# A change to a kernel

A Trainium2 kernel in raw Bass. Each change is traced through the code before it is run; then its result is given, and at the end why.

## The inputs

From the reference program:

~~~python
kernel_name = 'mk_recurrent_d2_jaxref_r8_b607f4'
~~~

The reference program's inputs, by name, type and shape:

~~~text
L0_attn_x: float32 [8, 512, 128]
L0_attn_w_qkv: float32 [128, 384]
L0_attn_b_qkv: float32 [384]
L0_attn_w_proj: float32 [128, 128]
L0_attn_b_proj: float32 [128]
L0_ffn_router_w: float32 [128, 8]
L0_ffn_w1: float32 [8, 128, 352]
L0_ffn_v1: float32 [8, 128, 352]
L0_ffn_w2: float32 [8, 352, 128]
L0_ffn_bias: float32 [128]
L1_attn_Wq: float32 [128, 128]
L1_attn_Wk: float32 [128, 128]
L1_attn_Wv: float32 [128, 128]
L1_attn_Wc: float32 [128, 128]
L1_attn_Ltri: float32 [16, 8, 8]
L1_ffn_Wr: float32 [128, 8]
L1_ffn_br: float32 [8]
L1_ffn_Wi: float32 [8, 128, 512]
L1_ffn_bi: float32 [8, 512]
L1_ffn_Wg: float32 [8, 128, 512]
L1_ffn_bg: float32 [8, 512]
L1_ffn_Wo: float32 [8, 512, 128]
L1_ffn_bo: float32 [8, 128]
L1_ffn_gamma: float32 [8, 128]
L1_ffn_beta: float32 [8, 128]
~~~

## The kernel

This version passes the check below. Parts that the changes do not touch are left out, as marked.

~~~python
from contextlib import ExitStack
import concourse.bass as bass
from concourse import mybir
F32 = mybir.dt.float32
F32R = mybir.dt.float32r
BF16 = mybir.dt.bfloat16
I32 = mybir.dt.int32
U32 = mybir.dt.uint32
ALU = mybir.AluOpType
ACT = mybir.ActivationFunctionType
AX = mybir.AxisListType.X
P = 128
EXPERTS = 8
SEQS = 8
SEQ = 512
QT = SEQ // P
TOK_TILES = SEQS * QT
# ... lines 18 to 20 left out
TILE = 512
TILES = 24
CHOICES = 2 * TOK_TILES
EPS_LN = 1e-5
EPS_EXPERT = 1e-12
def build(nc, x, w_qkv, b_qkv, w_proj, b_proj, router_w, w1, v1, w2, ffn_bias,
          Wq, Wk, Wv, Wc, Ltri, Wr, br, Wi, bi, Wg, bg, Wo, bo, gamma, beta, out):
    D = x.shape[2]
    F0 = w1.shape[2]
    F1 = Wi.shape[2]
# ... lines 31 to 38 stand in the diff
            return ctx.enter_context(nc.sbuf_tensor(name, shape, dt))
        def sem(name):
            return ctx.enter_context(nc.semaphore(name))
        ps = ctx.enter_context(nc.psum_tensor("ps", [P, 8, 512], F32))
# ... lines 43 to 49 stand in the diff
        ident = sb("ident", [P, P])
        before = sb("before", [P, P], BF16)
# ... lines 52 to 61 left out
        half = sb("half", [P, TOK_TILES])
        LOQ, LOK, BQ, BK, BV, NROWS = 0, 1, 2, 6, 10, 11
        rows = sb("rows", [1, NROWS, P])
# ... lines 65 to 75 left out
        wv_hi = sb("wv_hi", [P, D], F32R)
# ... lines 77 to 82 stand in the diff
        w3_lo = sb("w3_lo", [P, 3, D], F32R)
        ltri = sb("ltri", [P, HD])
        ldiag = sb("ldiag", [P, HEADS, HD])
        ldiagT = sb("ldiagT", [P, P])
        bdiag = sb("bdiag", [P, P])
# ... lines 88 to 90 left out
        stats = sb("stats", [P, TOK_TILES, 6])
        mv = sb("mv", [P, TOK_TILES, 2])
        veps = sb("veps", [P, TOK_TILES])
        rstd = sb("rstd", [P, TOK_TILES])
# ... lines 95 to 108 left out
        first = sb("first", [P, EXPERTS])
# ... lines 110 to 112 left out
        pos = sb("pos", [P, CHOICES], U32)
# ... lines 114 to 117 left out
        rden = sb("rden", [P, QT, 4])
# ... lines 119 to 124 stand in the diff
        emean = sb("emean", [P, 4])
        everstd = sb("everstd", [P, 2, 4])
        def stage():
            space = ExitStack()
            count = [0]
            def take(*shape, dt=F32):
                count[0] += 1
                return space.enter_context(nc.sbuf_tensor(f"stage{len(stages)}_{count[0]}", [P, *shape], dt)
                                           )[tuple([slice(None)] * (1 + len(shape)))]
            stages.append(space)
# ... lines 135 to 141 stand in the diff
        Qs = take_r(GROUPS, SEQ)
        Ks = take_r(2, SEQ)
# ... lines 144 to 154 left out
        take, take_r = stage()
# ... lines 156 to 164 left out
        take, take_r = stage()
        wu_hi = take_r(2, 2 * F1)
        wu_lo = take_r(2, 2 * F1)
        gT_hi = take_r(2, TILE)
# ... lines 169 to 175 stand in the diff
        ysb = take(2, 4, D)
# ... lines 177 to 183 stand in the diff
        ld_x = sem("ld_x")
        ld_x_again = sem("ld_x_again")
        ld_a = sem("ld_a")
        ld_b = sem("ld_b")
        zero_set = sem("zero_set")
        slots_zero = sem("slots_zero")
# ... lines 190 to 193 left out
        pe_setup = sem("pe_setup")
        setup_ev = sem("setup_ev")
        setup_done = sem("setup_done")
        two = lambda name: [sem(f"{name}{L}") for L in range(2)]
        veps_set, rstd_set, xn_set = two("veps_set"), two("rstd_set"), two("xn_set")
        tp_done, xhi_set, xlo_set = two("tp_done"), two("xhi_set"), two("xlo_set")
# ... lines 200 to 205 stand in the diff
        vec_in = [sem(f"vec_in{r}") for r in range(2)]
        w_hi_set, w_lo_set = two("w_hi_set"), two("w_lo_set")
        gT_mm, ghi_set, glo_set = two("gT_mm"), two("ghi_set"), two("glo_set")
# ... lines 209 to 217 stand in the diff
        stored = sem("stored")
        proj_mm, hi_set, lo_set, stack_set = (
            sem("proj_mm"), sem("hi_set"), sem("lo_set"), sem("stack_set"))
# ... lines 221 to 235 left out
        def spread(ap, axis, shape):
            return ap.unsqueeze(axis).to_broadcast(shape)
# ... lines 238 to 268 left out
        N_A, N_B = 8, 7
# ... lines 270 to 272 left out
        def _(sp):
# ... lines 274 to 284 left out
            sp.dma_start(ltri[:, :], Ltri.rearrange("h e f -> (h e) f")).then_inc(ld_b, 16)
            nb = 4 * EXPERTS
# ... lines 287 to 295 stand in the diff
                for row, src in ((24, m_hi), (25, m_lo)):
# ... lines 297 to 310 left out
            def expert_loads(L):
# ... lines 312 to 314 left out
                def expert_of(i):
                    return sp.value_load(eid[0:1, bass.ds(i, 1)], min_val=0, max_val=EXPERTS - 1)
                def load_up(i, r, e=None):
                    e = expert_of(i) if e is None else e
                    for n, w in enumerate((gate, up)):
                        sp.dma_start(wraw[:, r, n * F:(n + 1) * F],
# ... lines 321 to 327 stand in the diff
                    wd = down[bass.ds(e, 1), :, :].rearrange("a f n -> (a f) n")
# ... lines 329 to 345 left out
                for i in range(2):
# ... lines 347 to 349 left out
                    if L == 1:
# ... lines 351 to 379 stand in the diff
                refill(TILES - 4, 0)
                refill(TILES - 3, 1, up=False)
                sp.wait_ge(down_mm[L], (TILES - 2) * nch)
# ... lines 383 to 395 stand in the diff
                        sp.wait_ge(qkv_mm, m + 1)
# ... lines 397 to 400 left out
            sp.wait_ge(pos_set[1], 2)
# ... lines 402 to 411 stand in the diff
            def fill(ap, value):
                pool.memset(ap, value).then_inc(pool_mem, 1)
            fill(ident[:, :], 0.0)
            fill(before[:, :], 1.0)
            fill(ones_b[:, :], 1.0)
            fill(before64[:, :], 1.0)
            fill(ones64[:, :], 1.0)
# ... lines 419 to 443 left out
            def outer(m):
                pool.wait_ge(qkv_set, m + 1)
                if m >= 2:
                    pool.wait_ge(kv_lo_set, m - 1)
                four = [P, HEADS, HD, HD]
                by_head = qkv[:, m % 4, :, :].rearrange("p n (h r) -> p n h r", r=HD)
# ... lines 450 to 469 stand in the diff
                def low_weights(i, r):
                    pool.wait_ge(w_hi_set[L], i + 1)
                    pool.tensor_tensor(wu_lo[:, r, 0:NW], wraw[:, r, 0:NW],
                                       wu_hi[:, r, 0:NW].bitcast(F32), ALU.subtract).then_inc(w_lo_set[L], 1)
# ... lines 474 to 536 stand in the diff
            pe.wait_ge(rows_set, 1)
            for n in range(NROWS):
                mm = pe.matmul(ps[:, 7, n:n + 1], rows[0:1, n, :], one_row[0:1, 0:1], start=True, stop=True)
# ... lines 540 to 542 left out
            for n in range(4):
                pe.transpose(ps[:, 5, n * P:(n + 1) * P], w4[:, n, :], ident[:, :])
# ... lines 545 to 574 stand in the diff
                router(SEQS - 1)
            def routing(L):
                pe.wait_ge(hot_set[L], 1)
                for e in range(EXPERTS):
                    mm = pe.matmul(ps[0:CHOICES, 3, e:e + 1],
# ... lines 580 to 685 left out
            def experts(L):
# ... lines 687 to 689 left out
                def turn(i, r, k):
                    pe.wait_ge(xg_in[L][r], (k + 1) * 16)
                    if not (isinstance(i, int) and i == 0):
# ... lines 693 to 699 stand in the diff
                    at, M = CH[L][f]
# ... lines 701 to 710 left out
                def down(i, r, f, k, fresh=False):
                    n, par = i * nch + f, (r * nch + f) % 2
                    M = CH[L][f][1]
# ... lines 714 to 723 left out
                def tile(i, r, k, fresh=False, more=True):
                    for f in range(nch):
                        if f < last:
                            up(i, r, f + 1, fresh=fresh and r == 0 and f + 1 < 2)
                        elif more:
                            up(i + 1, 1 - r, 0)
                        if f == 0 and more:
                            turn(i + 1, 1 - r, k + r)
                        down(i, r, f, k, fresh=fresh)
# ... lines 733 to 742 left out
            def chunk(m, s, k, now):
# ... lines 744 to 770 left out
                if now(-1):
# ... lines 772 to 775 left out
                    if now(-2):
# ... lines 777 to 782 stand in the diff
            pe.wait_ge(w_stack_set, 1)
            steps(pe, attend)
            pe.wait_ge(attn_set, SEQS + 1)
# ... lines 786 to 791 left out
            pe.wait_ge(attn1_set, TOK_TILES)
            experts(1)
# ... lines 794 to 803 stand in the diff
# ... lines 804 to 836 left out
            def experts(L):
                nch = len(CH[L])
                def high_rows(i, r):
                    act.wait_ge(gT_mm[L], i + 1)
# ... lines 841 to 855 stand in the diff
                        if L == 1 and f == 0:
                            act.wait_ge(dn_in[L][r], (k + 1) * 16 * NDN[L])
                        if not (first and r == 0 and f < 2):
                            act.wait_ge(h_set[L], n - 1)
                        act.wait_ge(gate_mm[L], n + 1)
                        if L == 0:
                            act.activation(gact[0:M, par, :], ps[0:M, 1 + 2 * par, :], ACT.Gelu).then_inc(act_set[L], 1)
                        else:
                            act.activation(gact[:, par, :], ps[:, 1 + 2 * par, :], ACT.Gelu,
                                           bias=ebcol[:, r, f:f + 1]).then_inc(gelu_set, 1)
# ... lines 866 to 879 stand in the diff
                with act.Fori(1, TILES // 2 - 1) as k:
# ... lines 881 to 884 left out
# ... lines 885 to 891 stand in the diff
                    act.activation(kv_hi[:, (s + 1) % 4, :], kv[:, (s + 1) % 2, :, :, :].rearrange("p h e d -> p (h e d)"),
                                   copy_f).then_inc(kv_hi_set, 1)
# ... lines 894 to 899 left out
                if now(-2):
# ... lines 901 to 903 left out
                    act.activation(attn[:, t, :] if isinstance(t, int) else
                                   attn[:, bass.ds(t, 1), :].rearrange("p a d -> p (a d)"),
                                   ps[:, 7, 0:P], copy_f).then_inc(attn1_set, 1)
# ... lines 907 to 930 stand in the diff
            def link(ins):
                ins.then_inc(dve_chain, 1)
                links[0] += 1
                dve.wait_ge(dve_chain, links[0])
            def split(hi, lo, src):
# ... lines 936 to 942 stand in the diff
                jrow = rows[0:1, :, :].rearrange("a n (j r) -> a n j r", j=4)
# ... lines 944 to 952 left out
                dve.tensor_copy(rows[0:1, BV, :], bqkv_row[0:1, 2 * D:3 * D]).then_inc(rows_set, 1)
                split(ws_hi[:, :, :, :].rearrange("p w g m -> p (w g m)"),
# ... lines 955 to 960 stand in the diff
                    lo_col = cols[:, LOQ + which:LOQ + which + 1]
                    at = (BQ, BK)[which]
# ... lines 963 to 975 left out
                dve.wait_ge(pe_setup, 3)
# ... lines 977 to 1007 stand in the diff
# ... lines 1008 to 1108 left out
            def experts(L):
                NW = 2 * (F0, F1)[L]
                nch = len(CH[L])
                def high_weights(i, r, k):
                    dve.wait_ge(up_in[L][r], (k + 1) * 32)
                    dve.tensor_copy(wu_hi[:, r, 0:NW], wraw[:, r, 0:NW]).then_inc(w_hi_set[L], 1)
# ... lines 1115 to 1128 stand in the diff
                        dve.bn_stats(estats[:, q, :], ysb[:, r, q, :]).then_inc(est_chain, 1)
                    even, odd = estats[:, :, 0:3], estats[:, :, 3:6]
                    dve.wait_ge(est_chain, i * 10 + 4)
# ... lines 1132 to 1137 left out
                    dve.tensor_scalar(eagg[:, 4, :], eagg[:, 2, :], 1.0 / D, EPS_EXPERT, ALU.mult, ALU.add
                                      ).then_inc(est_chain, 1)
                    dve.wait_ge(est_chain, i * 10 + 10)
                    dve.scalar_tensor_tensor(everstd[:, r, :], eagg[:, 3, :], 0.25, eagg[:, 4, :],
# ... lines 1142 to 1151 stand in the diff
                        dve.wait_ge(act_set[L], n + 1)
                        if not (first and r == 0 and f < 2):
                            dve.wait_ge(down_mm[L], n - 1)
                        if L == 0:
                            dve.wait_ge(up_mm[L], n + 1)
                            dve.tensor_tensor(hT[0:M, par, :], ps[0:M, 2 + 2 * par, :], gact[0:M, par, :],
                                              ALU.mult).then_inc(h_set[L], 1)
                        else:
                            dve.scalar_tensor_tensor(hT[:, par, :], gsig[:, par, :], 1.0, gact[:, par, :],
                                                     ALU.add, ALU.mult).then_inc(h_set[L], 1)
                        if f == 0 and not last:
                            high_weights(i + 1, 1 - r, k + r)
# ... lines 1164 to 1170 stand in the diff
                low_rows(0, 0)
# ... lines 1172 to 1176 left out
                k = TILES // 2 - 1
# ... lines 1178 to 1184 stand in the diff
                    r = (s + 1) % 4
# ... lines 1186 to 1202 left out
            def combine(L):
                if L == 0:
# ... lines 1205 to 1219 stand in the diff
                        ins = dve.tensor_tensor(zg[:, r, :, :], zg[:, r, :, :],
                                                spread(fbias_bc[:, :], 1, [P, QT, D]), ALU.add)
                    ins.then_inc(z_ready[L], 1)
                def add(b):
                    r = b % 2
                    dve.wait_ge(silu_set[L], b + 1)
# ... lines 1226 to 1244 stand in the diff
                ins = dve.tensor_copy(Km[g], spread(zero_col[:, :], 2, [P, 4, SEQ]))
            ins.then_inc(km_zero, 1)
            link(dve.memset(vaug[:, :, :, HD:HD + 1], 1.0))
            dve.sem_inc(attn_set, 1)
            dve.sem_inc(w_stack_set, 1)
# ... lines 1250 to 1256 stand in the diff
            combine(1)
# ... lines 1258 to 1276 left out
~~~

## The check

Each version is built for the chip and then run in the instruction-level simulator with its race detector on. The run must end, and the outputs must be finite and agree with the reference within bounds. A version can fail by a data race, a semaphore race, a deadlock, NaN or inf, wrong values, a read of memory that it has not written, or a refusal by the build. The simulator fills memory that was never written with NaN and refuses most reads of bytes that still belong to an earlier tile.

## Change 1, to the kernel above

~~~diff
--- before.py
+++ after.py
@@ -31,8 +31,10 @@
     SCALE = float(HD) ** -0.5
     CH = [[(0, 128), (128, 128), (256, F0 - 256)], [(c * 128, 128) for c in range(F1 // 128)]]
     FMAX = F1
-    slots_x = nc.dram_tensor("slots_x", [TILES * TILE, D], F32, kind="Internal").ap()
-    slots_y = nc.dram_tensor("slots_y", [TILES * TILE, D], F32, kind="Internal").ap()
+    DX = D + 1
+    slots_x = [nc.dram_tensor(f"slots_x{L}", [TILES * TILE, DX], F32, kind="Internal").ap() for L in range(2)]
+    TOKENS = SEQS * SEQ
+    token_y = nc.dram_tensor("token_y", [1 + 2 * TOKENS, D], F32, kind="Internal").ap()
     ctx = ExitStack()
     with ctx:
         def sb(name, shape, dt=F32):
@@ -43,7 +45,7 @@
         with nc.sbuf_tensor("Km01", [P, 2, 4, SEQ], F32R) as Km01:
             pass
         xres = sb("xres", [P, TOK_TILES, D])
-        xn = sb("xn", [P, TOK_TILES, D])
+        xn = sb("xn", [P, TOK_TILES, DX])
         attn = sb("attn", [P, TOK_TILES, D])
         xT_hi = sb("xT_hi", [P, SEQS, SEQ], F32R)
         xT_lo = sb("xT_lo", [P, SEQS, SEQ], F32R)
@@ -77,6 +79,8 @@
         wv_lo = sb("wv_lo", [P, D], F32R)
         wproj = sb("wproj", [P, D])
         wrout = sb("wrout", [P, 2, EXPERTS])
+        wr_hi = sb("wr_hi", [P, 2, EXPERTS], F32R)
+        wr_lo = sb("wr_lo", [P, 2, EXPERTS], F32R)
         w4 = sb("w4", [P, 4, D])
         w4T = sb("w4T", [P, 4, D])
         w3_hi = sb("w3_hi", [P, 3, D], F32R)
@@ -119,6 +123,8 @@
         nmax = sb("nmax", [P, 2, 16])
         m_hi = sb("m_hi", [16, 2, P], F32R)
         m_lo = sb("m_lo", [16, 2, P], F32R)
+        ids = sb("ids", [P, TILES, 4], U32)
+        ids_now = sb("ids_now", [P, 2, 4], U32)
         ebcol = sb("ebcol", [P, 2, 8])
         estats = sb("estats", [P, 4, 6])
         eagg = sb("eagg", [P, 5, 4])
@@ -135,7 +141,8 @@
             return take, lambda *shape: take(*shape, dt=F32R)
         stages = []
         take, take_r = stage()
-        zeros = take(4096)
+        NZ = TILES * TILE * DX // P // 3
+        zeros = take(NZ)
         wstack = take(2, GROUPS * 4, 32)
         stages[-1].close()
         take, take_r = stage()
@@ -169,7 +176,8 @@
         gT_lo = take_r(2, TILE)
         wraw = take(2, 2 * F1)
         wdn = take(2, 4, D)
-        xg = take(2, 4, D)
+        xg = take(2, 4, DX)
+        xb = take(2, 4, D)
         gact = take(2, TILE)
         gsig = take(2, TILE)
         hT = take(2, TILE)
@@ -177,7 +185,7 @@
         vecs = take(2, 3, D)
         stages[-1].close()
         take, take_r = stage()
-        yg = take(2, QT * 2, D)
+        yg = take(2, 2, QT, D)
         zg = take(2, QT, D)
         sg = take(2, QT, D)
         stages[-1].close()
@@ -200,6 +208,7 @@
         logit_mm, z_set, e_set = two("logit_mm"), two("z_set"), two("e_set")
         hot_set, tot_mm, carry_set = two("hot_set"), two("tot_mm"), two("carry_set")
         pos_mm, pos_set, scattered = two("pos_mm"), two("pos_set"), two("scattered")
+        row_set, ids_set, ids_now_set = two("row_set"), two("ids_set"), two("ids_now_set")
         up_in = [[sem(f"up_in{L}{r}") for r in range(2)] for L in range(2)]
         xg_in = [[sem(f"xg_in{L}{r}") for r in range(2)] for L in range(2)]
         dn_in = [[sem(f"dn_in{L}{r}") for r in range(2)] for L in range(2)]
@@ -209,9 +218,9 @@
         gate_mm, up_mm, act_set = two("gate_mm"), two("up_mm"), two("act_set")
         h_set, down_mm, y_read = two("h_set"), two("down_mm"), two("y_read")
         xb_set, y_set = sem("xb_set"), two("y_set")
-        est_chain, evar_set, erstd_set, xhat_set, gam_set = (
-            sem("est_chain"), sem("evar_set"), sem("erstd_set"), sem("xhat_set"), sem("gam_set"))
-        y_stored = [[sem(f"y_stored{L}{r}") for r in range(2)] for L in range(2)]
+        est_chain, evar_set, erstd_set, xhat_set = (
+            sem("est_chain"), sem("evar_set"), sem("erstd_set"), sem("xhat_set"))
+        rows_go, y_stored = two("rows_go"), two("y_stored")
         gelu_set, w_stack_set = sem("gelu_set"), sem("w_stack_set")
         gathered = [[sem(f"gathered{L}{r}") for r in range(2)] for L in range(2)]
         z_ready, silu_set, x_set = two("z_ready"), two("silu_set"), two("x_set")
@@ -287,9 +296,10 @@
             sp.dma_start(ebias_rows[0:nb, :], bi.rearrange("e (c p) -> (e c) p", p=P)).then_inc(ld_b, 16)
             sp.dma_start(ebias_rows[nb:2 * nb, :], bg.rearrange("e (c p) -> (e c) p", p=P)).then_inc(ld_b, 16)
             sp.wait_ge(zero_set, 1)
-            fill = slots_x.rearrange("(p a) d -> p (a d)", p=P)
-            for n in range(3):
-                sp.dma_start(fill[:, n * 4096:(n + 1) * 4096], zeros).then_inc(slots_zero, 16)
+            for L in range(2):
+                fill = slots_x[L].rearrange("(p a) d -> p (a d)", p=P)
+                for n in range(3):
+                    sp.dma_start(fill[:, n * NZ:(n + 1) * NZ], zeros).then_inc(slots_zero, 16)
             def max_rows(u, r, g):
                 sp.wait_ge(mhi_set, u + 1)
                 sp.wait_ge(mlo_set, u + 1)
@@ -321,7 +331,7 @@
                                      w[bass.ds(e, 1), :, :].rearrange("a p n -> (a p) n")).then_inc(up_in[L][r], 16)
                 def load_x(i, r):
                     sp.dma_start(xg[:, r, :, :].rearrange("p k d -> p (k d)"),
-                                 slots_x[bass.ds(i * TILE, TILE), :].rearrange("(p k) d -> p (k d)", p=P)
+                                 slots_x[L][bass.ds(i * TILE, TILE), :].rearrange("(p k) d -> p (k d)", p=P)
                                  ).then_inc(xg_in[L][r], 16)
                 def load_down(i, r, e=None):
                     e = expert_of(i) if e is None else e
@@ -351,29 +361,26 @@
                         load_vecs(i, i)
                 sp.wait_ge(w_lo_set[L], 1)
                 load_up(2, 0)
-                def store_y(i, r):
-                    sp.wait_ge(y_set[1], i + 1)
-                    sp.dma_start(slots_y[bass.ds(i * TILE, TILE), :].rearrange("(p k) d -> p (k d)", p=P),
-                                 ysb[:, r, :, :].rearrange("p q d -> p (q d)")).then_inc(y_stored[1][r], 16)
-                def refill(i, r, down=True, up=True, turn_over=True):
-                    e0 = expert_of(i) if L == 1 and turn_over else None
+                def refill(i, r, down=True, up=True, later=True):
+                    e0 = expert_of(i) if L == 1 and later else None
                     e1 = expert_of(i + 1) if down else None
                     e3 = expert_of(i + 3) if up else None
                     if down:
                         sp.wait_ge(down_mm[L], i * nch)
                         load_down(i + 1, 1 - r, e1)
-                    if L == 1 and turn_over:
-                        store_y(i - 2, r)
+                    if L == 1 and later:
+                        sp.wait_ge(y_set[1], i - 1)
                         load_vecs(i, r, e0)
                     if up:
                         sp.wait_ge(w_lo_set[L], i + 2)
                         load_up(i + 3, 1 - r, e3)
                     sp.wait_ge(gT_mm[L], i + 1)
+                    sp.wait_ge(ids_set[L], i + 1)
                     if L == 1:
                         sp.wait_ge(xb_set, i + 1)
                     load_x(i + 2, r)
-                refill(0, 0, down=False, turn_over=False)
-                refill(1, 1, turn_over=False)
+                refill(0, 0, down=False, later=False)
+                refill(1, 1, later=False)
                 with sp.Fori(1, (TILES - 2) // 2 - 1) as k:
                     refill(k * 2, 0)
                     refill(k * 2 + 1, 1)
@@ -383,13 +390,28 @@
                 load_down(TILES - 1, 1)
                 if L == 1:
                     for i in (TILES - 2, TILES - 1):
-                        store_y(i - 2, i % 2)
+                        sp.wait_ge(y_set[1], i - 1)
                         load_vecs(i, i % 2)
-                    for i in (TILES - 2, TILES - 1):
-                        store_y(i, i % 2)
             sp.wait_ge(attn_set, SEQS + 1)
             sp.dma_start(xres[:, :, :], x.rearrange("s (t p) d -> p (s t) d", p=P)).then_inc(ld_x_again, 16)
+            def load_outputs(L):
+                sp.wait_ge(y_stored[L], 64 * TILES)
+                for b in range(SEQS):
+                    if b >= 2:
+                        sp.wait_ge(z_ready[L], b - 1)
+                    for n in range(2):
+                        at = 1 + n * TOKENS + b * SEQ
+                        sp.dma_start(yg[:, b % 2, n, :, :],
+                                     token_y[at:at + SEQ, :].rearrange("(t p) d -> p t d", p=P)
+                                     ).then_inc(gathered[L][b % 2], 16)
+                    if L == 1 and b >= 2:
+                        store_out(b - 2)
+            def store_out(b):
+                sp.wait_ge(x_set[1], b + 1)
+                sp.dma_start(out[b, :, :].rearrange("(t p) d -> p t d", p=P),
+                             xres[:, QT * b:QT * (b + 1), :]).then_inc(stored, 16)
             expert_loads(0)
+            load_outputs(0)
             def load_chunk(m, s, k, now):
                 if now(4):
                     if now(0):
@@ -402,10 +424,9 @@
             sp.wait_ge(xlo_set[1], SEQS)
             chunk_steps(sp, load_chunk)
             expert_loads(1)
-            for b in range(SEQS):
-                sp.wait_ge(x_set[1], b + 1)
-                sp.dma_start(out[b, :, :].rearrange("(t p) d -> p t d", p=P),
-                             xres[:, QT * b:QT * (b + 1), :]).then_inc(stored, 16)
+            load_outputs(1)
+            store_out(SEQS - 2)
+            store_out(SEQS - 1)
             sp.wait_ge(stored, 16 * SEQS)
         @block.gpsimd
         def _(pool):
@@ -450,20 +471,31 @@
                 pool.tensor_tensor(kv[:, m % 2, :, :, :], spread(by_head[:, 1, :, :], 2, four),
                                    spread(by_head[:, 2, :, :], 3, four), ALU.mult).then_inc(kv_set, 1)
             def norm_and_scatter(L):
-                pool.wait_ge(veps_set[L], 1)
-                pool.tensor_tensor(rstd[:, :], veps[:, :], half[:, :], ALU.pow).then_inc(rstd_set[L], 1)
-                pool.wait_ge(pos_set[L], 1)
+                for b in range(SEQS):
+                    t = slice(b * QT, (b + 1) * QT)
+                    pool.wait_ge(veps_set[L], b + 1)
+                    pool.tensor_tensor(rstd[:, t], veps[:, t], half[:, t], ALU.pow).then_inc(rstd_set[L], 1)
                 if L == 0:
-                    pool.wait_ge(slots_zero, 48)
-                if L == 1:
+                    pool.wait_ge(slots_zero, 96)
+                else:
                     for m in (0, 1):
                         outer(m)
-                for c in range(CHOICES):
-                    if L == 1 and c % 2 == 0 and c // 2 + 2 < TOK_TILES:
-                        outer(c // 2 + 2)
-                    pool.indirect_dma_start(
-                        out=slots_x, out_offset=bass.IndirectOffsetOnAxis(ap=pos[:, c:c + 1], axis=0),
-                        in_=xn[:, c // 2, :], in_offset=None).then_inc(scattered[L], 16)
+                for n in range(2):
+                    if n == 1:
+                        pool.wait_ge(scattered[L], 16 * TOK_TILES)
+                    pool.wait_ge(xn_set[L], SEQS)
+                    pool.iota(xn[:, :, D:DX], [[P, TOK_TILES], [0, 1]], base=1 + n * TOKENS, channel_multiplier=1,
+                              allow_small_or_imprecise_dtypes=True).then_inc(row_set[L], 1)
+                    pool.wait_ge(row_set[L], n + 1)
+                    pool.wait_ge(pos_set[L], 1)
+                    for t in range(TOK_TILES):
+                        c = 2 * t + n
+                        m = (n * TOK_TILES + t) // 2 + 2
+                        if L == 1 and t % 2 == 0 and m < TOK_TILES:
+                            outer(m)
+                        pool.indirect_dma_start(
+                            out=slots_x[L], out_offset=bass.IndirectOffsetOnAxis(ap=pos[:, c:c + 1], axis=0),
+                            in_=xn[:, t, :], in_offset=None).then_inc(scattered[L], 16)
             def experts(L):
                 NW = 2 * (F0, F1)[L]
                 nch = len(CH[L])
@@ -474,63 +506,68 @@
                 def add_bias(i, r, k):
                     pool.wait_ge(vec_in[r], (k + 1) * 48)
                     pool.wait_ge(xg_in[L][r], (k + 1) * 16)
-                    pool.wait_ge(y_stored[L][r], (k + 1) * 16)
-                    pool.tensor_tensor(ysb[:, r, :, :], xg[:, r, :, :],
+                    if not (isinstance(i, int) and i < 2):
+                        pool.wait_ge(y_read[L], i - 1)
+                    pool.tensor_tensor(xb[:, r, :, :], xg[:, r, :, 0:D],
                                        spread(vecs[:, r, 0, :], 1, [P, 4, D]), ALU.add).then_inc(xb_set, 1)
-                def finish(i, r):
+                def root(i, r):
                     pool.wait_ge(evar_set, i + 1)
                     pool.tensor_tensor(everstd[:, r, :], everstd[:, r, :], half[:, 0:4], ALU.pow
                                        ).then_inc(erstd_set, 1)
-                    pool.wait_ge(xhat_set, i + 1)
-                    pool.tensor_tensor(ysb[:, r, :, :], ysb[:, r, :, :],
-                                       spread(vecs[:, r, 1, :], 1, [P, 4, D]), ALU.mult).then_inc(gam_set, 1)
-                    pool.wait_ge(gam_set, i + 1)
-                    pool.tensor_tensor(ysb[:, r, :, :], ysb[:, r, :, :],
-                                       spread(vecs[:, r, 2, :], 1, [P, 4, D]), ALU.add).then_inc(y_set[L], 1)
+                def rows_of_tile(i, r, stored):
+                    pool.wait_ge(ids_set[L], i + 1)
+                    if not (isinstance(i, int) and i < 2):
+                        pool.wait_ge(y_stored[L], stored * 64)
+                    pool.tensor_copy(ids_now[:, r, :], ids[:, i, :] if isinstance(i, int) else
+                                     ids[:, bass.ds(i, 1), :].rearrange("p a q -> p (a q)")).then_inc(ids_now_set[L], 1)
+                def scatter(i, r):
+                    pool.wait_ge(ids_now_set[L], i + 1)
+                    pool.wait_ge((y_read[0], y_set[1])[L], i + 1)
+                    pool.sem_inc(rows_go[L], 1)
+                    for q in range(4):
+                        pool.indirect_dma_start(
+                            out=token_y, out_offset=bass.IndirectOffsetOnAxis(ap=ids_now[:, r, q:q + 1], axis=0),
+                            in_=ysb[:, r, q, :], in_offset=None).then_inc(y_stored[L], 16)
                 low_weights(0, 0)
                 low_weights(1, 1)
                 if L == 0:
-                    with pool.Fori(1, TILES // 2) as k:
+                    def rows(i, r):
+                        rows_of_tile(i, r, i)
+                        scatter(i, r)
+                    low_weights(2, 0)
+                    rows(0, 0)
+                    with pool.Fori(1, TILES // 2 - 1) as k:
                         for r in range(2):
-                            low_weights(k * 2 + r, r)
+                            low_weights(k * 2 + r + 1, 1 - r)
+                            rows(k * 2 + r - 1, 1 - r)
+                    low_weights(TILES - 1, 1)
+                    for i in range(TILES - 3, TILES):
+                        rows(i, i % 2)
                     return
+                def tile(i, r, k, more=True):
+                    if more:
+                        low_weights(i + 1, 1 - r)
+                    rows_of_tile(i - 1, 1 - r, i - 2)
+                    add_bias(i, r, k)
+                    root(i - 1, 1 - r)
+                    if not (isinstance(i, int) and i < 2):
+                        scatter(i - 2, r)
                 add_bias(0, 0, 0)
-                low_weights(2, 0)
-                add_bias(1, 1, 0)
-                finish(0, 0)
-                with pool.Fori(1, TILES // 2 - 1) as k:
-                    low_weights(k * 2 + 1, 1)
-                    add_bias(k * 2, 0, k)
-                    finish(k * 2 - 1, 1)
-                    low_weights(k * 2 + 2, 0)
-                    add_bias(k * 2 + 1, 1, k)
-                    finish(k * 2, 0)
-                low_weights(TILES - 1, 1)
-                add_bias(TILES - 2, 0, TILES // 2 - 1)
-                finish(TILES - 3, 1)
-                add_bias(TILES - 1, 1, TILES // 2 - 1)
-                finish(TILES - 2, 0)
-                finish(TILES - 1, 1)
-            def gather(L):
-                for r in range(2):
-                    pool.wait_ge(y_stored[L][r], 16 * (TILES // 2 + 1))
-                pool.wait_ge(down_mm[L], TILES * len(CH[L]))
-                for b in range(SEQS):
-                    r = b % 2
-                    if b >= 2:
-                        pool.wait_ge(z_ready[L], b - 1)
-                    for n in range(2 * QT):
-                        c = 2 * QT * b + n
-                        pool.indirect_dma_start(
-                            out=yg[:, r, n, :], out_offset=None, in_=slots_y,
-                            in_offset=bass.IndirectOffsetOnAxis(ap=pos[:, c:c + 1], axis=0)
-                        ).then_inc(gathered[L][r], 16)
+                for i in range(1, 4):
+                    tile(i, i % 2, i // 2)
+                with pool.Fori(2, TILES // 2 - 1) as k:
+                    for r in range(2):
+                        tile(k * 2 + r, r, k)
+                tile(TILES - 2, 0, TILES // 2 - 1)
+                tile(TILES - 1, 1, TILES // 2 - 1, more=False)
+                rows_of_tile(TILES - 1, 1, TILES - 2)
+                root(TILES - 1, 1)
+                scatter(TILES - 2, 0)
+                scatter(TILES - 1, 1)
             norm_and_scatter(0)
             experts(0)
-            gather(0)
             norm_and_scatter(1)
             experts(1)
-            gather(1)
         @block.tensor
         def _(pe):
             pe.wait_ge(pool_mem, 9)
@@ -545,30 +582,30 @@
             nb = 8 * EXPERTS
             pe.transpose(ps[:, 3, 0:nb], ebias_rows[:, :], ident[0:nb, 0:nb])
             pe.transpose(ps[:, 4, 0:P], ldiag[:, :, :].rearrange("p h d -> p (h d)"), ident[:, :]).then_inc(pe_setup, 1)
-            pe.wait_ge(setup_ev, 1)
-            pe.matmul(ps[:, 4, P:2 * P], ldiagT[:, :], ldiagT[:, :], start=True, stop=True).then_inc(pe_setup, 1)
-            pe.wait_ge(setup_ev, 2)
-            pe.matmul(ps[:, 4, 2 * P:3 * P], bdiag[:, :], w4T[:, 3, :], start=True, stop=True).then_inc(pe_setup, 1)
+            def combine_weights():
+                pe.wait_ge(setup_ev, 1)
+                pe.matmul(ps[:, 4, P:2 * P], ldiagT[:, :], ldiagT[:, :], start=True, stop=True).then_inc(pe_setup, 1)
+                pe.wait_ge(setup_ev, 2)
+                pe.matmul(ps[:, 4, 2 * P:3 * P], bdiag[:, :], w4T[:, 3, :], start=True, stop=True
+                          ).then_inc(pe_setup, 1)
             def norm(L):
                 def router(b):
                     pe.wait_ge(xhi_set[L], b + 1)
                     pe.wait_ge(xlo_set[L], b + 1)
                     for t in range(QT):
                         at = (b * QT + t) * EXPERTS
-                        for n, half_x in enumerate((xT_hi, xT_lo)):
-                            mm = pe.matmul(ps[:, 2, at:at + EXPERTS],
-                                           half_x[:, b, t * P:(t + 1) * P].bitcast(F32), wrout[:, L, :],
-                                           start=(n == 0), stop=(n == 1))
+                        tok = slice(t * P, (t + 1) * P)
+                        for n, (half_x, half_w) in enumerate(((xT_hi, wr_hi), (xT_hi, wr_lo), (xT_lo, wr_hi))):
+                            mm = pe.matmul(ps[:, 2, at:at + EXPERTS], half_x[:, b, tok], half_w[:, L, :],
+                                           start=(n == 0), stop=(n == 2))
                     mm.then_inc(logit_mm[L], 1)
-                if L == 0:
-                    pe.wait_ge(ld_a, 16 * N_A)
                 for b in range(SEQS):
                     pe.wait_ge(xn_set[L], b + 1)
                     if b >= 2:
                         pe.wait_ge(xhi_set[L], b - 1)
                         pe.wait_ge(xlo_set[L], b - 1)
                     for t in range(QT):
-                        mm = pe.transpose(ps[:, b % 2, t * P:(t + 1) * P], xn[:, b * QT + t, :], ident[:, :])
+                        mm = pe.transpose(ps[:, b % 2, t * P:(t + 1) * P], xn[:, b * QT + t, 0:D], ident[:, :])
                     mm.then_inc(tp_done[L], 1)
                     if b >= 1:
                         router(b - 1)
@@ -693,7 +730,7 @@
                         pe.wait_ge(ghi_set[L], i)
                         pe.wait_ge(glo_set[L], i)
                     for q in range(4):
-                        mm = pe.transpose(ps[:, 0, q * P:(q + 1) * P], xg[:, r, q, :], ident[:, :])
+                        mm = pe.transpose(ps[:, 0, q * P:(q + 1) * P], xg[:, r, q, 0:D], ident[:, :])
                     mm.then_inc(gT_mm[L], 1)
                 def up(i, r, f, fresh=False):
                     n, par = i * nch + f, (r * nch + f) % 2
@@ -777,6 +814,7 @@
                         pe.wait_ge(y1T_set, m - 1)
                     pe.transpose(ps[:, 6, 0:P], y1[:, (s - 1) % 2, :], ident[:, :]).then_inc(y1T_mm, 1)
             norm(0)
+            combine_weights()
             routing(0)
             pe.wait_ge(setup_done, 1)
             pe.wait_ge(pos_set[0], 2)
@@ -794,10 +832,10 @@
         @block.scalar
         def _(act):
             ident_f, copy_f = ACT.Identity, ACT.Copy
-            def norm(L):
-                for b in range(SEQS):
-                    act.wait_ge(tp_done[L], b + 1)
-                    act.activation(xT_hi[:, b, :], ps[:, b % 2, :], copy_f).then_inc(xhi_set[L], 1)
+            def high_tokens(L, b):
+                act.wait_ge(tp_done[L], b + 1)
+                act.activation(xT_hi[:, b, :], ps[:, b % 2, :], copy_f).then_inc(xhi_set[L], 1)
+            def exponentials(L):
                 act.wait_ge(z_set[L], 1)
                 act.activation(elog[:, :, :], logits[:, :, :], ACT.Exp).then_inc(e_set[L], 1)
             def attend(u, g, b, now):
@@ -841,15 +879,9 @@
                     act.activation(gT_hi[:, r, :], ps[:, 0, :], copy_f).then_inc(ghi_set[L], 1)
                 def write_y(i, r, k):
                     act.wait_ge(down_mm[L], (i + 1) * nch)
-                    act.wait_ge(y_stored[L][r], (k + 1) * 16)
+                    act.wait_ge(ids_now_set[L], i + 1)
                     act.activation(ysb[:, r, :, :].rearrange("p q d -> p (q d)"), ps[:, 5 + r, :], copy_f
                                    ).then_inc(y_read[L], 1)
-                def store(i, r):
-                    if L == 1:
-                        return
-                    act.wait_ge(y_read[L], i + 1)
-                    act.dma_start(slots_y[bass.ds(i * TILE, TILE), :].rearrange("(p k) d -> p (k d)", p=P),
-                                  ysb[:, r, :, :].rearrange("p q d -> p (q d)")).then_inc(y_stored[L][r], 16)
                 def tile(i, r, k, first=False, last=False):
                     for f in range(nch):
                         n, par, M = i * nch + f, (r * nch + f) % 2, CH[L][f][1]
@@ -866,14 +898,10 @@
                             act.wait_ge(up_mm[L], n + 1)
                             act.activation(gsig[:, par, :], ps[:, 2 + 2 * par, :], ACT.Tanh, scale=0.5,
                                            bias=ebcol[:, r, 4 + f:5 + f]).then_inc(act_set[L], 1)
-                        if L == 0 and f == 0 and not (first and r == 0):
+                        if L == 0 and f == nch - 1 and not (first and r == 0):
                             write_y(i - 1, 1 - r, k - 1 + r)
                         if f == 1 and not last:
                             high_rows(i + 1, 1 - r)
-                        if f == nch - 1 and not (first and r == 0):
-                            store(i - 1, 1 - r)
-                for r in range(2):
-                    act.sem_inc(y_stored[L][r], 16)
                 high_rows(0, 0)
                 tile(0, 0, 0, first=True)
                 tile(1, 1, 0, first=True)
@@ -885,7 +913,6 @@
                 tile(k * 2 + 1, 1, k, last=True)
                 if L == 0:
                     write_y(TILES - 1, 1, k)
-                store(TILES - 1, 1)
             def chunk(m, s, k, now):
                 if now(1):
                     act.wait_ge(kv_set, m + 2)
@@ -907,24 +934,30 @@
                 if now(-1):
                     act.wait_ge(y1T_mm, m)
                     act.activation(y1T[:, (s - 1) % 2, :], ps[:, 6, 0:P], copy_f).then_inc(y1T_set, 1)
-            def gate(L):
-                for b in range(SEQS):
-                    r = b % 2
-                    act.wait_ge(z_ready[L], b + 1)
-                    if b >= 2:
-                        act.wait_ge(x_set[L], b - 1)
-                    act.activation(sg[:, r, :, :], zg[:, r, :, :], ACT.Silu).then_inc(silu_set[L], 1)
+            def gate(L, b):
+                r = b % 2
+                act.wait_ge(z_ready[L], b + 1)
+                if b >= 2:
+                    act.wait_ge(x_set[L], b - 1)
+                act.activation(sg[:, r, :, :], zg[:, r, :, :], ACT.Silu).then_inc(silu_set[L], 1)
+            for b in range(SEQS):
+                high_tokens(0, b)
+            exponentials(0)
             act.wait_ge(setup_done, 1)
-            norm(0)
-            act.wait_ge(slots_zero, 48)
+            act.wait_ge(slots_zero, 96)
             act.wait_ge(w_stack_set, 1)
             steps(act, attend)
             experts(0)
-            gate(0)
-            norm(1)
+            for b in range(SEQS + 2):
+                if b < SEQS:
+                    gate(0, b)
+                if b >= 2:
+                    high_tokens(1, b - 2)
+            exponentials(1)
             chunk_steps(act, chunk)
             experts(1)
-            gate(1)
+            for b in range(SEQS):
+                gate(1, b)
         @block.vector
         def _(dve):
             links = [0]
@@ -936,7 +969,6 @@
                 link(dve.tensor_copy(hi, src))
                 link(dve.tensor_tensor(lo, src, hi.bitcast(F32), ALU.subtract))
             def setup():
-                dve.memset(zeros, 0.0).then_inc(zero_set, 1)
                 link(dve.memset(rows[:, :, :], 0.0))
                 link(dve.memset(wstack, 0.0))
                 dve.wait_ge(ld_a, 16 * N_A)
@@ -955,6 +987,8 @@
                       ws_lo[:, :, :, :].rearrange("p w g m -> p (w g m)"),
                       wstack.rearrange("p w h r -> p (w h r)"))
                 split(wv_hi[:, :], wv_lo[:, :], wqkv[:, 2 * D:3 * D])
+                split(wr_hi[:, :, :], wr_lo[:, :, :], wrout[:, :, :])
+            def setup_end():
                 dve.wait_ge(pe_setup, 1)
                 link(dve.tensor_copy(cols[:, :], ps[:, 7, 0:NROWS]))
                 for which in range(2):
@@ -977,31 +1011,29 @@
                 dve.tensor_copy(bdiag[:, :], ps[:, 4, P:2 * P]).then_inc(setup_ev, 1)
                 dve.wait_ge(pe_setup, 4)
                 dve.tensor_copy(wcomb[:, :], ps[:, 4, 2 * P:3 * P]).then_inc(setup_done, 1)
-            def statistics(t):
-                link(dve.bn_stats(stats[:, t, :], xres[:, t, :]))
-                return dve.bn_aggr(mv[:, t, :], stats[:, t, :])
-            def norm(L):
-                if L == 0:
-                    dve.wait_ge(ld_x, 16)
-                    for t in range(TOK_TILES):
-                        link(statistics(t))
-                dve.tensor_scalar(veps[:, :], mv[:, :, 1], EPS_LN, None, ALU.add).then_inc(veps_set[L], 1)
-                dve.wait_ge(rstd_set[L], 1)
+            def statistics(L, b):
+                tiles = range(b * QT, (b + 1) * QT)
+                for t in tiles:
+                    ins = dve.bn_stats(stats[:, t, :], xres[:, t, :])
+                link(ins)
+                for t in tiles:
+                    ins = dve.bn_aggr(mv[:, t, :], stats[:, t, :])
+                link(ins)
+                t = slice(b * QT, (b + 1) * QT)
+                dve.tensor_scalar(veps[:, t], mv[:, t, 1], EPS_LN, None, ALU.add).then_inc(veps_set[L], 1)
+            def normed(L, b):
+                dve.wait_ge(rstd_set[L], b + 1)
                 if L == 1:
                     dve.wait_ge(scattered[0], 16 * CHOICES)
-                def low(b):
-                    dve.wait_ge(xhi_set[L], b + 1)
-                    dve.wait_ge(tp_done[L], b + 1)
-                    dve.tensor_tensor(xT_lo[:, b, :], ps[:, b % 2, :], xT_hi[:, b, :].bitcast(F32),
-                                      ALU.subtract).then_inc(xlo_set[L], 1)
-                for b in range(SEQS):
-                    for t in range(b * QT, (b + 1) * QT):
-                        ins = dve.tensor_scalar(xn[:, t, :], xres[:, t, :], mv[:, t, 0:1], rstd[:, t:t + 1],
-                                                ALU.subtract, ALU.mult)
-                    ins.then_inc(xn_set[L], 1)
-                    if b >= 1:
-                        low(b - 1)
-                low(SEQS - 1)
+                for t in range(b * QT, (b + 1) * QT):
+                    ins = dve.tensor_scalar(xn[:, t, 0:D], xres[:, t, :], mv[:, t, 0:1], rstd[:, t:t + 1],
+                                            ALU.subtract, ALU.mult)
+                ins.then_inc(xn_set[L], 1)
+            def low_tokens(L, b):
+                dve.wait_ge(xhi_set[L], b + 1)
+                dve.wait_ge(tp_done[L], b + 1)
+                dve.tensor_tensor(xT_lo[:, b, :], ps[:, b % 2, :], xT_hi[:, b, :].bitcast(F32),
+                                  ALU.subtract).then_inc(xlo_set[L], 1)
             def routing(L):
                 S3 = [P, TOK_TILES, EXPERTS]
                 dve.wait_ge(logit_mm[L], SEQS)
@@ -1115,14 +1147,17 @@
                 def low_rows(i, r):
                     dve.wait_ge(gT_mm[L], i + 1)
                     dve.wait_ge(ghi_set[L], i + 1)
+                    dve.tensor_copy(ids[:, i, :] if isinstance(i, int) else
+                                    ids[:, bass.ds(i, 1), :].rearrange("p a q -> p (a q)"),
+                                    xg[:, r, :, D]).then_inc(ids_set[L], 1)
                     dve.tensor_tensor(gT_lo[:, r, :], ps[:, 0, :], gT_hi[:, r, :].bitcast(F32),
                                       ALU.subtract).then_inc(glo_set[L], 1)
-                def finish(i, r):
+                def finish(i, r, k):
                     dve.wait_ge(down_mm[L], (i + 1) * nch)
                     dve.wait_ge(xb_set, i + 1)
-                    y = ysb[:, r, :, :]
-                    dve.scalar_tensor_tensor(y.rearrange("p q d -> p (q d)"), ps[:, 5 + r, :], 0.5,
-                                             y.rearrange("p q d -> p (q d)"), ALU.mult, ALU.add
+                    dve.wait_ge(ids_now_set[L], i + 1)
+                    dve.scalar_tensor_tensor(ysb[:, r, :, :].rearrange("p q d -> p (q d)"), ps[:, 5 + r, :], 0.5,
+                                             xb[:, r, :, :].rearrange("p q d -> p (q d)"), ALU.mult, ALU.add
                                              ).then_inc(y_read[L], 1)
                     dve.wait_ge(y_read[L], i + 1)
                     for q in range(4):
@@ -1142,10 +1177,16 @@
                                              ALU.mult, ALU.add).then_inc(evar_set, 1)
                 def normalize(i, r):
                     dve.wait_ge(erstd_set, i + 1)
+                    y = ysb[:, r, :, :]
                     for q in range(4):
-                        ins = dve.tensor_scalar(ysb[:, r, q, :], ysb[:, r, q, :], emean[:, q:q + 1],
-                                                everstd[:, r, q:q + 1], ALU.subtract, ALU.mult)
+                        ins = dve.scalar_tensor_tensor(y[:, q, :], y[:, q, :], emean[:, q:q + 1], vecs[:, r, 1, :],
+                                                       ALU.subtract, ALU.mult)
                     ins.then_inc(xhat_set, 1)
+                    dve.wait_ge(xhat_set, i + 1)
+                    for q in range(4):
+                        ins = dve.scalar_tensor_tensor(y[:, q, :], y[:, q, :], everstd[:, r, q:q + 1], vecs[:, r, 2, :],
+                                                       ALU.mult, ALU.add)
+                    ins.then_inc(y_set[L], 1)
                 def tile(i, r, k, first=False, last=False):
                     for f in range(nch):
                         n, par, M = i * nch + f, (r * nch + f) % 2, CH[L][f][1]
@@ -1164,7 +1205,7 @@
                         if f == 1 and not last:
                             low_rows(i + 1, 1 - r)
                         if L == 1 and f == 1 and not (first and r == 0):
-                            finish(i - 1, 1 - r)
+                            finish(i - 1, 1 - r, k - 1 + r)
                         if L == 1 and f == 2 and not (first and r == 0):
                             normalize(i - 1, 1 - r)
                 high_weights(0, 0, 0)
@@ -1178,7 +1219,7 @@
                 tile(k * 2, 0, k)
                 tile(k * 2 + 1, 1, k, last=True)
                 if L == 1:
-                    finish(TILES - 1, 1)
+                    finish(TILES - 1, 1, k)
                     normalize(TILES - 1, 1)
             def chunk(m, s, k, now):
                 if now(1):
@@ -1205,15 +1246,15 @@
                     dve.wait_ge(ld_x_again, 16)
                 def weigh(b):
                     r = b % 2
-                    dve.wait_ge(gathered[L][r], 16 * 2 * QT * (b // 2 + 1))
+                    dve.wait_ge(gathered[L][r], 16 * 2 * (b // 2 + 1))
                     if b >= 2:
                         dve.wait_ge(silu_set[L], b - 1)
                     for q in range(QT):
-                        ins = dve.tensor_scalar(zg[:, r, q, :], yg[:, r, 2 * q, :],
+                        ins = dve.tensor_scalar(zg[:, r, q, :], yg[:, r, 0, q, :],
                                                 wsel[:, b * QT + q, 0:1], None, ALU.mult)
                     link(ins)
                     for q in range(QT):
-                        ins = dve.scalar_tensor_tensor(zg[:, r, q, :], yg[:, r, 2 * q + 1, :],
+                        ins = dve.scalar_tensor_tensor(zg[:, r, q, :], yg[:, r, 1, q, :],
                                                        wsel[:, b * QT + q, 1:2], zg[:, r, q, :], ALU.mult, ALU.add)
                     if L == 0:
                         link(ins)
@@ -1226,19 +1267,32 @@
                     link(dve.tensor_tensor(sg[:, r, :, :], sg[:, r, :, :], rows_of(attn, b), ALU.mult))
                     ins = dve.tensor_tensor(rows_of(xres, b), rows_of(xres, b), sg[:, r, :, :], ALU.add)
                     ins.then_inc(x_set[L], 1)
-                    dve.wait_ge(x_set[L], b + 1)
+                for b in range(SEQS + 3):
+                    if b < SEQS:
+                        weigh(b)
+                    if 1 <= b <= SEQS:
+                        add(b - 1)
                     if L == 0:
-                        for t in range(b * QT, (b + 1) * QT):
-                            link(statistics(t))
-                for b in range(SEQS):
-                    weigh(b)
-                    if b >= 1:
-                        add(b - 1)
-                add(SEQS - 1)
+                        if 1 <= b <= SEQS:
+                            dve.wait_ge(x_set[L], b)
+                            statistics(1, b - 1)
+                        if 2 <= b <= SEQS + 1:
+                            normed(1, b - 2)
+                        if b >= 3:
+                            low_tokens(1, b - 3)
+            dve.memset(zeros, 0.0).then_inc(zero_set, 1)
+            dve.wait_ge(ld_x, 16)
+            for b in range(SEQS):
+                statistics(0, b)
             setup()
-            norm(0)
+            for b in range(SEQS + 1):
+                if b < SEQS:
+                    normed(0, b)
+                if b >= 1:
+                    low_tokens(0, b - 1)
+            setup_end()
             routing(0)
-            dve.wait_ge(slots_zero, 48)
+            dve.wait_ge(slots_zero, 96)
             link(dve.memset(vaug, 0.0))
             link(dve.memset(zero_col[:, :], 0.0))
             for g in range(GROUPS):
@@ -1250,7 +1304,6 @@
             steps(dve, attend)
             experts(0)
             combine(0)
-            norm(1)
             routing(1)
             chunk_steps(dve, chunk)
             experts(1)
~~~

### Trace

1. Hunks in order.
 - Setup buffers: `slots_x` becomes two DRAM tensors with `DX = D + 1` columns. `slots_y` becomes `token_y`, [1+2*TOKENS, D]. `xn` and `xg` are widened. `wr_hi/lo`, `ids`, `ids_now` and `xb` are new, and `zeros` and `yg` are reshaped.
 - Semaphores: `row_set`, `ids_set`, `ids_now_set` and `rows_go` are new. `gam_set` goes, and `y_stored` becomes one per layer.
 - SP: six zero fills, no `store_y`, a wait on `ids_set`, and `load_outputs`/`store_out`.
 - Pool: rstd per sequence, `iota` row numbers in two scatter passes, per-tile scatter to `token_y`, no `gather`.
 - PE: router in three F32R products (bank 2), `combine_weights` after `norm(0)`, no `ld_a` wait.
 - ACT: `high_tokens`, a changed `write_y`, no store, gate interleaved with layer 1 tokens.
 - DVE: statistics first, `setup` split, an `ids` copy, `normalize` takes gamma and beta, combine pipelined with norm.

2. Zero fill. NZ = 24*512*129/128/3 = 4128. A partition of `slots_x[L]` has 96*129 = 12384 = 3*4128 elements, so the slices fit exactly. Six DMAs give 96, and Pool, ACT and DVE all wait 96. DVE's wait precedes its memsets over that stage. Closed.

3. Row numbers. `iota` gives 1 + n*4096 + 128t + p, at most 8192, exact in fp32 and inside the 8193 rows of `token_y`. `load_outputs` reads `at = 1 + n*TOKENS + b*SEQ` as `(t p)`, the same numbering. Choice c = 2t+n matches `wsel[..., 0:1]` and `1:2` with `yg[:, r, 0/1]`. Empty slots carry 0 and go to the spare row 0, which is never read.

4. Can the second `iota` overwrite a column still being sent? It waits `scattered[L] >= 16*TOK_TILES` = 512 when exactly 32 DMAs have been issued, so the count is unambiguous. `row_set >= n+1` precedes the DMAs. For layer 1, `normed` waits `scattered[0] >= 1024` and Pool waits `xn_set[1] >= 8`. PE reads only columns 0:D, while `iota` writes only column D. Closed.

5. Outer products in layer 1: pass 0 calls m = 2..17 and pass 1 calls 18..31 (32 and 33 are filtered). With 0 and 1 first, every m occurs once. The first two now precede the `pos_set` wait; can that cycle? DVE runs `routing(1)` without needing Pool beyond rstd, so qkv still arrives. Closed on the printed lines; who writes `qkv_set` is left out.

6. Initial order. DVE: zeros, statistics, `setup`, normed/low, `setup_end`. Pool supplies rstd per b. PE T(1) needs xn 2, issued before low(0); `router(0)` needs xlo 1, given by low(0). PE reaches `combine_weights` after router(7), and DVE reaches `setup_end` after low(7); `setup_ev` and `pe_setup` then alternate as before. `wr_hi/lo` are split in `setup` after the `ld_a` wait, before any `xlo_set`, so PE's removed wait is covered. The ACT `setup_done` wait comes after `exponentials(0)`, whose `z_set` comes from routing after `setup_end`. Router operands are both F32R in SBUF, and groups at separate columns finish one at a time in bank 2. As the Trainium skill's page on PSUM says, a later `first_mm` clears bits and not data. Closed.

7. Layer 0 combine pipeline, DVE trip b: weigh(b), add(b-1), statistics(b-1), normed(b-2), low(b-3). ACT trip b: gate(b), high(b-2). At b=2: gate(2) needs weigh(2) and x_set 1 (add(0), trip 1), and both come before high(0). High(0) needs normed(0), after add(1), which needs gate(1), done. At b=3, low(0) needs high(0). PE T(1) needs xn 2 from trip 3, and router(0) then needs low(0), also trip 3. Last: normed(7) at b=9, high(7) at b=9, low(7) at b=10; the ranges reach 9 and 10. No cycle. rstd comes from Pool in `norm_and_scatter(1)`, reached once experts(0) ends.

8. Layer 0 experts, Pool: lw0, lw1, lw2, rows(0); k=1: lw3, rows1, lw4, rows2; k=10: lw21, rows19, lw22, rows20; then lw23, rows21..23. ACT `write_y(0)` in tile 1 at f=2 waits `ids_now_set >= 1`. Pool gives that after lw2, whose `w_hi_set >= 3` comes from DVE tile 1 f=0. PE `up(2,0)` needs lw2, which is done. rows(1) waits y_read 2, in ACT tile 2, and PE's `up(3,0)` needs lw3, already issued. No deadlock.

9. Buffer reuse there. `rows_of_tile(i, r, i)` waits 64*i, every DMA issued so far, so a partial count cannot pass it. ACT writes `ysb` only after `ids_now_set >= i+1`, hence after tile i-2 left it. SP reloads `xg` after gT_mm and `ids_set`, so the DVE read of column D is covered. Float to U32 is converted by `tensor_copy`, and `ids` is written before Pool reads it.

10. Layer 1, Pool: tile(1) = lw2, rows 0, add_bias 1, root 0; tile(2) = lw3, rows 1, add_bias 2, root 1, scatter 0. add_bias(2) needs vecs(2): SP refill(2) waits down_mm 8 and y_set 1. y_set 1 needs root(0), already issued; down_mm 8 needs DVE tile 1 and lw2. finish(1) needs ids_now 2 (rows 1) and xb_set 2, both earlier. normalize(1) needs root(1), after add_bias(2). No cycle. A middle tile repeats this. At the end rows_of_tile(23) waits 22*64 with scatters 0..21 issued, then scatters 22 and 23 give 1536 = 64*24, SP's wait.

11. Layer 1 values and hazards. `(y - mean)*gamma`, then `*rstd + beta`, equals the old order. `xhat_set` separates the passes. `xb[r]` is rewritten after `y_read >= i-1`, so after finish(i-2). `vecs` reloads after `y_set >= i-1`, covering both readers. DVE's `vecs` read is covered by `xb_set`, since Pool waited `vec_in`. The ACT `sem_inc` that used to hold back the first `ysb` write is gone; the new `xb` write waits `vec_in` and `xg_in`, whose opening SP waits are left out.

12. `load_outputs`: `gathered` gets 32 per b and weigh waits 32*(b//2+1). The reload of b waits `z_ready >= b-1`. `yg` lies over expert buffers, but all 1536 of `y_stored` imply every y_read or y_set, and those imply the last down_mm. In layer 1, store_out(b-2) needs add(b-2), with weigh(b-1) already loaded. Stores 6 and 7 follow. Layer 1 scatters come after DVE's combine(0), so after the reads of `token_y`.

13. Do duplicates on row 0 race? The four DMAs of one tile have no wait between them and may all write row 0. The Trainium skill's DMA page says a repeated index keeps one writer's data; here nobody reads that row. Between tiles the 64*i waits (layer 0) separate them, and in layer 1 scatter j follows a wait for all but scatter j-1. Whether the detector objects to write-write on the spare row is not shown by the code. `rows_go` has no waiter, so it orders nothing.

14. Space. Growth is at most xb 4096, xn 128, ids 384, wr 128, zeros 128, and xg plus ids_now 64 bytes: about 4.8 KiB. Left-out buffers prevent a total.

15. Forecast: no certain fault was found. The riskiest access is the `ysb` scatter with its reuse, closed by `pool.wait_ge(y_stored[L], stored * 64)` ahead of `ids_now_set`. The remaining possible fault is the unordered writes to row 0, then space. A pass is expected.

Verdict before the run: it passes the check (chance of passing: 69 in 100).

### Result

The version failed with a data race.

~~~text
RaceCondition: Single-core race (core 0)
WRITE(token_y) without proper synchronization with prior op WRITE(token_y) that updates y_stored0 to 144, but this WRITE only waited on y_stored0 >= 128. Both are SDMA packets (numbered per (queue, engine) ring, over the whole run, in the order their producers registered them): prior is packets on SWDGE queue 0 (qPoolDynamic) engines 0,1,2,3,4,5,6,7,8,9,10,11,12,13,14,15 (#72 on engine 0); current is packets on SWDGE queue 0 (qPoolDynamic) engines 0,1,2,3,4,5,6,7,8,9,10,11,12,13,14,15 (#73 on engine 0): the two DMAs spray these bytes over their engines differently (or the simulator does not kn [cut]
Prior Instruction I-1595 :  PL DMACopy out=[dt.float32@token_y_set:[[128, 8193], [1, 128]]] in=[dt.float32@stage4_12_set:[[1024, 128], [1, 128]], dt.uint32@ids_now_set:[[8, 128], [1, 1]], R[Pool_last_index_1593]] queue=qPoolDynamic mode=Copy oob_is_err=True cce_op=AluOpType.bypass single_packet=False ant_dge_precooked=False  update:S[y_stored0]+=16
Current Instruction I-1598 :  PL DMACopy out=[dt.float32@token_y_set:[[128, 8193], [1, 128]]] in=[dt.float32@stage4_12_set+128:[[1024, 128], [1, 128]], dt.uint32@ids_now_set+1:[[8, 128], [1, 1]], R[Pool_last_index_1596]] queue=qPoolDynamic mode=Copy oob_is_err=True cce_op=AluOpType.bypass single_packet=False ant_dge_precooked=False  update:S[y_stored0]+=16
~~~

## Trying a fix

Step 13 named this: in `scatter`, tile 2's first two DMAs (`y_stored0` to 144, next waiting only >= 128) both write spare row 0. Layer 1's 22/23 lack separation too. Waiting before every DMA for all issued ones covers every pair.

~~~diff
--- before.py
+++ after.py
@@ -526,4 +526,6 @@
                     pool.sem_inc(rows_go[L], 1)
                     for q in range(4):
+                        if q > 0 or not (isinstance(i, int) and i == 0):
+                            pool.wait_ge(y_stored[L], i * 64 + q * 16)
                         pool.indirect_dma_start(
                             out=token_y, out_offset=bass.IndirectOffsetOnAxis(ap=ids_now[:, r, q:q + 1], axis=0),
~~~

Before DMA q of tile i exactly 4i + q scatters are issued, so the wait for 64i + 16q needs them all complete and no partial count can pass. Pool waits only for its own issued DMAs, so no cycle arises, and no space is added. Row 0 may still repeat inside one DMA, which the message does not object to and nobody reads. The larger risk is a second fault, in layer 1 or the pipelined combine, that this stop hid. Chance of passing: 72 in 100.

The patched version passed the check.

The run confirms that the waits in `scatter` clear the reported race and that nothing hidden behind it fails; the patched version was not run on a chip. The patch cures the overlap between DMAs, but adds more order than needed: scatters of distinct token rows now wait for each other too, so the four of a tile no longer overlap. Row 0 may still repeat inside one DMA.

## Why change 1 failed

The rule is that of two DMAs which write the same bytes the later may be issued only once the earlier is known complete, even on one queue: within one ring a write after an earlier write is not ordered, and nothing is ordered across engines. The Trainium skill's DMA page names the completion semaphore as the order an author has. Before the change, each tile was stored by one plain DMA to its own rows of `slots_y`, so no two stores of a layer shared a row.

On a chip (not run) the results would not be harmed: `load_outputs` starts at row 1, so row 0 is never read. Only the checker objects.

The trace in hindsight. Step 13 reached the place and left it open: "Whether the detector objects to write-write on the spare row is not shown by the code." Step 15 then forecast a pass. The check's own text fails "a data race", with no exemption for bytes that nobody reads. Dead data answers whether values are harmed, not whether two writes are ordered.

The slots were not counted: 24*512 = 12288 slots against 8192 choices leave 4096 empty, about 171 per tile on average. That is more than the 128 slots of one q column, so some tile must name row 0 in two of its DMAs. The collision was certain rather than "possible".

Step 13 also says that the waits separate the tiles of layer 0. That holds: `rows_of_tile` skips its wait only where `i` is a Python int below 2, and layer 0's tile 1 comes from the `Fori`, so `scatter(1, 1)` followed `scatter(0, 0)` with one. Step 13's layer 1 sentence is inexact: at `tile(i)` with i from 3 up, the wait of `(i - 2) * 64` covers every scatter issued before `scatter(i - 2, r)`. Only the final `scatter(TILES - 1, 1)` followed `scatter(TILES - 2, 0)` without a wait. The waits of the patched version close this gap.

Step 14's space doubt did not come about: the failing version reached the simulator.

To carry over. When a change scatters padding through indirect DMAs, count how many padded entries share a destination row, and treat unordered writes to a dump row as a race for this checker even if no one reads it.
